# A change to a kernel

A Trainium2 kernel in raw Bass. Each change is traced through the code before it is run; then its result is given, and at the end why.

## The inputs

From the reference program:

~~~python
kernel_name = 'mk_audio_tower_d1_tok_audfeat1024_r4_abd26c'
~~~

The reference program's inputs, by name, type and shape:

~~~text
x: float32 [16, 2048, 64]
L0_tok_W: float32 [1024, 256]
L0_tok_b: float32 [256]
L0_tok_gamma: float32 [1024]
L0_tok_beta: float32 [1024]
L0_attn_W_q: float32 [512, 256]
L0_attn_W_k: float32 [512, 256]
L0_attn_W_v: float32 [256, 256]
L0_attn_W_alpha_w: float32 [512, 256]
L0_attn_W_alpha_b: float32 [512]
L0_attn_W_o: float32 [256, 256]
L0_ffn_w_red: float32 [256, 16]
L0_ffn_wg: float32 [8, 16]
L0_ffn_W1: float32 [8, 256, 512]
L0_ffn_b1: float32 [8, 512]
L0_ffn_W2: float32 [8, 512, 256]
L0_ffn_b2: float32 [8, 256]
~~~

## The kernel

This version passes the check below. Parts that the changes do not touch are left out, as marked.

~~~python
from contextlib import ExitStack
import numpy as np
import concourse.bass as bass
from concourse import mybir
F32 = mybir.dt.float32
F16 = mybir.dt.float16
I32 = mybir.dt.int32
U32 = mybir.dt.uint32
ALU = mybir.AluOpType
ACT = mybir.ActivationFunctionType
AX = mybir.AxisListType.X
P = 128
B, L, DIN = 16, 2048, 64
STRIDE, PATCH = 8, 16
GROUP = STRIDE * DIN
NG = L // STRIDE
NTOK = (L - PATCH) // STRIDE + 1
KG = GROUP // P
KC = 2 * KG
D = 256
DC = D // P
HEADS, DH = 8, 64
HD = HEADS * DH
E, FF = 8, 512
FC = FF // P
TILES = 2 * B
CH = 32
NCH = 2 * P // CH
CT = P // CH
ROWC = D + 2
SLOTS = (B * NTOK + E * (P - 1)) // P
RING = 6
ROUNDS, REST = divmod(SLOTS, RING)
LN_EPS = 1e-5
V_EPS = 1e-8
NEG = -1.0e30
OUT_OF_RANGE = 1 << 20
ROUND = 1.5 * 2 ** 23
WS = 64.0
SPAN = CH + 1
class Steps:
    def __init__(self, engine, sem, per):
        self.engine, self.sem, self.per = engine, sem, per
    def begin(self, n):
        self.base, self.done = n * self.per, 0
    def step(self, instruction):
        instruction.then_inc(self.sem, 1)
        self.done += 1
    def settle(self, hold=lambda engine, value: value):
        self.engine.wait_ge(self.sem, hold(self.engine, self.base + self.done))
    def end(self):
        assert self.done == self.per, (self.done, self.per)
def build(nc, x, tok_W, tok_b, tok_gamma, tok_beta, W_q, W_k, W_v, W_aw, W_ab, W_o,
          w_red, wg, W1, b1, W2, b2, out):
    with ExitStack() as ctx:
        def sb(name, shape, dt=F32):
            return ctx.enter_context(nc.sbuf_tensor(name, shape, dt))
        def sem(name):
            return ctx.enter_context(nc.semaphore(name))
        token_rows = nc.dram_tensor("token_rows", [B, NTOK, ROWC], F32, kind="Internal").ap()
        lam_by_chunk = nc.dram_tensor("lam_by_chunk", [B, NCH, HEADS, SPAN], F32, kind="Internal").ap()
        lam_by_head = nc.dram_tensor("lam_by_head", [B * HEADS, 2 * P], F32, kind="Internal").ap()
        out_rows = out.rearrange("b n d -> (b n) d")
        banks = ctx.enter_context(nc.psum_tensor("banks", [P, 8, 512], F32))
        rows = sb("rows", [P, TILES, ROWC])
        vo = sb("vo", [P, TILES, D])
        w1h = sb("w1h", [P, E * DC, FF], F16)
        w1l = sb("w1l", [P, E * DC, FF], F16)
        w2h = sb("w2h", [P, E * FC, D], F16)
        w2l = sb("w2l", [P, E * FC, D], F16)
        bsum = sb("bsum", [P, 2, B * HEADS])
        asum = sb("asum", [P, 2, B * HEADS])
        wrg = sb("wrg", [P, DC, E])
        ident = sb("ident", [P, P])
        shift = sb("shift", [P, P])
        corner = sb("corner", [P, P])
        ones = sb("ones", [P, P])
        before = sb("before", [P, P])
        chunk_mask = sb("chunk_mask", [P, CT, CH])
        mask4 = sb("mask4", [P, CT, HEADS])
        last_row = sb("last_row", [P, 1])
        decay_in = sb("decay_in", [P, HEADS, SPAN])
        head_state_in = sb("head_state_in", [P, 2 * P])
        one_col = sb("one_col", [P, 1])
        minus_half = sb("minus_half", [P, 1])
        plus_half = sb("plus_half", [E, 1])
        minus_veps = sb("minus_veps", [P, 1])
        colsum = sb("colsum", [P, D])
        tok_bias = sb("tok_bias", [P, D])
        alpha_bias = sb("alpha_bias", [P, HD])
        bias_hl = sb("bias_hl", [2 * E, FF + D], F16)
        minus_low = sb("minus_low", [2 * E, 1])
        pick_expert = sb("pick_expert", [2 * E, E, P], F16)
        early = sb("early", [P, 6272])
        wtok = early[:, 0:2048].rearrange("p (k d) -> p k d", k=KC)
        gT = early[:, 2048:3076].rearrange("p (k g) -> p k g", k=KG)
        xg = early[:, 3076:4100].rearrange("p (j r) -> p j r", j=2)
        q_sb = early[:, 4100:4612]
        qk = early[:, 4612:5124]
        al = early[:, 5124:5636]
        sp = early[:, 5636:6148]
        beta_wide = early[:, 4100:5124].rearrange("p (k m) -> p k m", k=KC)
        proj = sb("proj", [P, 3072])
        wqka_h = proj[:, 0:1536].bitcast(F16).rearrange("p (c o) -> p c o", c=DC)
        wqka_l = proj[:, 1536:3072].bitcast(F16).rearrange("p (c o) -> p c o", c=DC)
        wv_h = sb("wv_h", [P, DC, D], F16)
# ... lines 107 to 129 left out
        for name, cols in (("bT", 256), ("aT", 256), ("m", 257), ("ea", 256), ("eb", 256), ("r", 257), ("lam", 256)):
            late[name] = proj[:, at:at + cols]
            at += cols
        lam_slots = proj[:, at:at + NCH * SPAN].rearrange("p (c s) -> p c s", c=NCH)
        lam_tile = early[:, 0:4 * HEADS * SPAN].rearrange("p (k f) -> p k f", k=4)
        lam_head = early[:, 4 * HEADS * SPAN:4 * HEADS * SPAN + 2 * P]
        resp = sb("resp", [P, HEADS + 1, SPAN])
        wsum = sb("wsum", [P, 2, CH])
        wbd = sb("wbd", [P, 4, P])
# ... lines 139 to 146 left out
        def over(cols):
            nonlocal at
            at += cols
            assert at <= TILES * D
            return flat[:, at - cols:at]
# ... lines 152 to 201 left out
        names = """consts consts2 const_steps_p wload wraw_ready misc_in tok_w_in wsplit_hi wsplit_lo
# ... lines 203 to 207 left out
            w_in w_hi w_lo
            ba_ready gate_steps gate_exp gate_args lam_done lam_slots_done lam_out
            lam_in_0 lam_in_1 lam_in_2 lam_in_3 lam_used wsum_ready ends_ready es_ready l_ready l_copied out_ready h2_done h2_steps var2_ready rstd2_ready
            xn2_ready t2_ready t2_evac lg_ready lg_copied lg_turned lg_done lam_head_in q_done
# ... lines 212 to 215 left out
        def bank(i, n=512):
            return banks[:, i, 0:n]
        def apart(engine, value):
            if not isinstance(value, int):
                value = engine.snap(engine.to_reg(value))
            engine.wait_ge(s["consts"], 1)
            return value
        block = ctx.enter_context(nc.Block())
        @block.sync
        def _(sp_):
            for m, w in enumerate((W_q, W_k, W_aw)):
                sp_.dma_start(raw[:, 4 * m:4 * m + 4, :], w.rearrange("(o p) c -> p o c", p=P)).then_inc(s["wraw_ready"], 16)
            sp_.dma_start(raw[:, 12:14, :], W_v.rearrange("(o p) c -> p o c", p=P)).then_inc(s["wraw_ready"], 16)
            sp_.dma_start(raw[:, 14:16, :], W_o.rearrange("(o p) c -> p o c", p=P)).then_inc(s["wraw_ready"], 16)
            def load_x(b):
                if not (isinstance(b, int) and b == 0):
                    sp_.wait_ge(s["xt_ready"], 2 * b)
                    sp_.wait_ge(s["gst_done"], b)
                sp_.dma_start(xg, x[b].rearrange("(j g r) c -> g j (r c)", j=2, r=STRIDE)).then_inc(s["x_in"], 16)
            def load_expert_part(n):
                if not (isinstance(n, int) and n == 0):
                    sp_.wait_ge(s["w_lo"], 2 * n)
                sp_.dma_start(stage1[:], W1.rearrange("e (c p) f -> (e c) p f", p=P)[n]).then_inc(s["w_in"], 16)
                sp_.dma_start(stage2[:].rearrange("p (q d) -> p q d", q=2),
                              W2.rearrange("e (n q p) d -> (e n) p q d", q=2, p=P)[n]).then_inc(s["w_in"], 16)
            for t2 in range(2):
                half = slice(DIN * t2, DIN * t2 + DIN)
                sp_.dma_start(wtok[half], tok_W.rearrange("(d k t) o -> t d k o", k=KC, t=2)[t2]).then_inc(s["tok_w_in"], 16)
                sp_.dma_start(gam_raw[half, :], tok_gamma.rearrange("(d t) -> d t", t=PATCH)).then_inc(s["tok_w_in"], 16)
                sp_.dma_start(bet_raw[half, :], tok_beta.rearrange("(d t) -> d t", t=PATCH)).then_inc(s["tok_w_in"], 16)
            sp_.dma_start(tok_b_wide[:], tok_b.partition_broadcast(P)).then_inc(s["misc_in"], 16)
            sp_.dma_start(alpha_bias[:], W_ab.partition_broadcast(P)).then_inc(s["misc_in"], 16)
            sp_.dma_start(wred_sb[:], w_red.rearrange("(c p) g -> p c g", p=P)).then_inc(s["misc_in"], 16)
            sp_.dma_start(wg_sb[:], wg).then_inc(s["misc_in"], 16)
            for half in range(2):
                two = slice(E * half, E * half + E)
                sp_.dma_start(bias_in[two, 0:FF], b1).then_inc(s["misc_in"], 16)
                sp_.dma_start(bias_in[two, FF:FF + D], b2).then_inc(s["misc_in"], 16)
            load_x(0)
            load_expert_part(0)
            load_x(1)
            load_x(2)
            with sp_.Fori(3, B) as b:
                load_expert_part(b - 2)
                load_x(b)
            load_expert_part(B - 2)
            load_expert_part(B - 1)
            sp_.wait_ge(s["lam_done"], 1)
            sp_.dma_start(lam_by_head, late["lam"]).then_inc(s["lam_out"], 16)
            sp_.wait_ge(s["lam_slots_done"], 1)
            for c in range(0, NCH, 2):
                sp_.dma_start(lam_by_chunk[:, c], lam_slots[:, c, :]).then_inc(s["lam_out"], 16)
            sp_.wait_ge(s["lam_out"], 16 * (1 + NCH))
            def load_tile_decays(p, k, first=False):
                if not first:
                    sp_.wait_ge(s["lam_used"], 4 * p + k - 3)
                sp_.dma_start(lam_tile[:, k, :], lam_by_chunk[2 * p + k // 2, CT * (k % 2):CT * (k % 2) + CT]
                              .rearrange("c h s -> c (h s)").unsqueeze(1).to_broadcast([CT, CH, HEADS * SPAN])
                              ).then_inc(s[f"lam_in_{k}"], 16)
            def load_head_decays(p, first=False):
                if not first:
                    sp_.wait_ge(s["q_done"], p)
                for half in range(2):
                    sp_.dma_start(lam_head[64 * half:64 * half + 64, :],
                                  lam_by_head.rearrange("(b h) t -> b h t", h=HEADS)[2 * p + half]
                                  .unsqueeze(0).to_broadcast([NCH, HEADS, 2 * P])).then_inc(s["lam_head_in"], 16)
            for k in range(4):
                load_tile_decays(0, k, True)
            load_head_decays(0, True)
            with sp_.Fori(1, TILES // 4) as p:
                for k in range(4):
                    load_tile_decays(p, k)
                load_head_decays(p)
        @block.tensor
        def _(pe):
            mm, tr = nc.tensor.matmul, nc.tensor.transpose
            pe.wait_ge(s["consts"], 1)
            pe.wait_ge(s["wraw_ready"], 80)
            for m in range(3):
                for c in range(DC):
                    for o in range(4):
                        last = tr(bank(2 * m + c)[:, o * P:o * P + P], raw[:, 4 * m + o, c * P:c * P + P], ident[:])
                    last.then_inc(s["wload"], 1)
            for m in range(2):
                for c in range(DC):
                    for o in range(2):
                        last = tr(bank(6 + m)[:, c * D + o * P:c * D + o * P + P], raw[:, 12 + 2 * m + o, c * P:c * P + P], ident[:])
                last.then_inc(s["wload"], 1)
            pe.wait_ge(s["beta_wide_ready"], 1)
            pe.wait_ge(s["wsplit_lo"], 2)
            for k in range(KC):
                last = mm(bank(1, D), beta_wide[:, k, :], wtok[:, k, :], start=(k == 0), stop=(k == KC - 1))
            last.then_inc(s["bias_ready"], 1)
            def column_sums():
                pe.wait_ge(s["gamma_done"], 1)
                for k in range(KC):
                    last = mm(bank(4, D), ones[:], wtok[:, k, :], start=(k == 0), stop=(k == KC - 1))
                last.then_inc(s["colsum_ready"], 1)
            def transpose_router():
                pe.wait_ge(s["router_prep"], 1)
                for c in range(DC):
                    tr(banks[0:16, 5, c * P:c * P + P], wred_sb[:, c, :], ident[:])
                tr(banks[0:16, 5, D:D + E], wg_sb[:, :], ident[0:E, 0:E]).then_inc(s["router_t"], 1)
            def multiply_router():
                pe.wait_ge(s["router_weights"], 1)
                for c in range(DC):
                    last = mm(banks[:, 6, c * E:c * E + E], router_T[:, c * P:c * P + P], router_T[:, D:D + E],
                              start=True, stop=True)
                last.then_inc(s["router_mm"], 1)
            def transpose_x(b, j):
                if j == 0:
                    pe.wait_ge(s["x_in"], 16 * (b + 1))
                if isinstance(b, int) and b == 0 and j == 0:
                    pe.wait_ge(s["wsplit_lo"], 8)
                else:
                    pe.wait_ge(s["xt_evac"], 2 * b + j)
                for k in range(KG):
                    last = tr(bank(0)[:, k * P:k * P + P], xg[:, j, k * P:k * P + P], ident[:])
                last.then_inc(s["xt_ready"], 1)
# ... lines 335 to 349 left out
            def transpose_xn(b):
                if not (isinstance(b, int) and b == 0):
                    pe.wait_ge(s["xlo_done"], b)
                for j in range(2):
                    pe.wait_ge(s["xn_ready"], 2 * b + j + 1)
                    for c in range(DC):
                        last = tr(bank(1)[:, c * D + j * P:c * D + j * P + P], xn[:, j, c * P:c * P + P], ident[:])
                last.then_inc(s["xnt_ready"], 1)
            def three(dst, pairs):
                n = 3 * len(pairs)
                i = 0
                for lh, ll, rh, rl in pairs:
                    for a, c in ((lh, rh), (lh, rl), (ll, rh)):
                        last = mm(dst, a, c, start=(i == 0), stop=(i == n - 1))
                        i += 1
                return last
# ... lines 366 to 377 left out
            def project_v(b, first=False):
                if not first:
                    pe.wait_ge(s["u_done"], b)
                for o in range(DC):
                    last = three(bank(7)[:, o * D:o * D + D],
                                 [(wv_h[:, c, o * P:o * P + P], wv_l[:, c, o * P:o * P + P], xnT_h[:, c, :], xnT_l[:, c, :])
                                  for c in range(DC)])
                last.then_inc(s["vt_ready"], 1)
            def project_out(b):
                pe.wait_ge(s["vl_done"], b + 1)
                pe.wait_ge(s["q_copied"], 2 * b + 2)
                for j in range(2):
                    last = three(bank(4)[:, j * D:j * D + D],
                                 [(vT_h[:, c, j * P:j * P + P], vT_l[:, c, j * P:j * P + P], wo_h[:, c, :], wo_l[:, c, :])
                                  for c in range(DC)])
                last.then_inc(s["vo_ready"], 1)
            def step(b, first=False, ahead=2):
                if ahead >= 1:
                    tokenise(b + 1, 0)
                    if first:
                        transpose_xn(b)
                    tokenise(b + 1, 1)
                if not first:
                    project_out(b - 1)
                project(b, 0, first)
                if ahead >= 2:
                    transpose_x(b + 2, 0)
                project(b, 1, first)
                if ahead >= 2:
                    transpose_x(b + 2, 1)
                project_v(b, first)
                if ahead >= 1:
                    transpose_xn(b + 1)
            transpose_x(0, 0)
            transpose_x(0, 1)
            column_sums()
            transpose_router()
            tokenise(0, 0)
            multiply_router()
            tokenise(0, 1)
            transpose_x(1, 0)
            transpose_x(1, 1)
            step(0, first=True)
            with pe.Fori(1, B - 2) as b:
                step(b)
            step(B - 2, ahead=1)
            step(B - 1, ahead=0)
            project_out(B - 1)
            pe.wait_ge(s["sp_done"], TILES)
            pe.wait_ge(s["xt_evac"], TILES)
            pe.wait_ge(s["xlo_done"], B)
            for k, src in enumerate((bsum, asum)):
                for j in range(2):
                    last = tr(banks[:, k, j * P:j * P + P], src[:, j, :], ident[:])
            last.then_inc(s["ba_ready"], 1)
            def chunk_end(p, k):
                pe.wait_ge(s["ends_ready"], apart(pe, 4 * p + k + 1))
                if k == 0 and not (isinstance(p, int) and p == 0):
                    pe.wait_ge(s["l_copied"], p)
                last = mm(bank(4, D), ends[:, k, :], vo[:, 4 * p + k, :], start=(k == 0), stop=(k == 3))
                if k == 3:
                    last.then_inc(s["l_ready"], 1)
            def mix(p, k):
                t = 4 * p + k
                b2_, j = k // 2, k % 2
                if not (isinstance(p, int) and t < 2):
                    pe.wait_ge(s["h2_done"], t - 1)
                pe.wait_ge(s["es_ready"], t + 1)
                mm(bank(2 + k % 2, D), wbd[:, k, :], vo[:, t, :], start=True, stop=False)
                if k == 0:
                    pe.wait_ge(s["q_done"], p + 1)
                    pe.wait_ge(s["l_copied"], p + 1)
                mm(bank(2 + k % 2, D), qst[64 * b2_:64 * b2_ + 64, j * P:j * P + P], lst[64 * b2_:64 * b2_ + 64, :],
                   start=False, stop=True).then_inc(s["out_ready"], 1)
            def transpose_xn2(t, w):
                pe.wait_ge(s["xn2_ready"], t + 1)
                if not (isinstance(t, int) and t == 0):
                    pe.wait_ge(s["t2_evac"], t)
                for c in range(DC):
                    last = tr(bank(6)[:, c * P:c * P + P], xn2[:, w, c * P:c * P + P], ident[:])
                last.then_inc(s["t2_ready"], 1)
            def logits(t, w):
                pe.wait_ge(s["t2_evac"], t + 1)
                for c in range(DC):
                    last = mm(banks[0:E, 0, 0:P], wrg[:, c, :], xT2[:, w, c * P:c * P + P], start=(c == 0), stop=(c == DC - 1))
                last.then_inc(s["lg_ready"], 1)
            def turn_logits(t):
                pe.wait_ge(s["lg_copied"], apart(pe, t + 1))
                tr(banks[:, 1, 0:E], lgT, ident[0:E, 0:E]).then_inc(s["lg_turned"], 1)
            def pair(p, ahead=True):
                for k in range(4):
                    mix(p, k)
                    if ahead:
                        chunk_end(p + 1, k)
                    t = 4 * p + k
                    if not (isinstance(p, int) and t < 4):
                        turn_logits(t - 4)
                    if not (isinstance(p, int) and t < 3):
                        logits(t - 3, (k + 1) % 2)
                    if not (isinstance(p, int) and t < 2):
                        transpose_xn2(t - 2, k % 2)
# ... lines 479 to 507 left out
            def transpose_rows(i):
                pe.wait_ge(s["xd_ready"], i + 1)
                if not (isinstance(i, int) and i == 0):
                    pe.wait_ge(s["xdl_done"], i)
                for c in range(DC):
                    last = tr(bank(2)[:, c * P:c * P + P], xnD[:, c * P:c * P + P], ident[:])
                last.then_inc(s["xdt_ready"], 1)
            def expert_of(i):
                return pe.value_load(sloti[0:1, bass.ds(i, 1)], min_val=0, max_val=E - 1)
            def up(i, e):
                pe.wait_ge(s["xdl_done"], i + 1)
                if not (isinstance(i, int) and i == 0):
                    pe.wait_ge(s["gelu_done"], i)
                for c in range(DC):
                    for x_, w in ((xh, w1h), (xh, w1l), (xl, w1h)):
                        mm(bank(0), x_[:, c, :], w[:, bass.ds(e * DC + c, 1), :].rearrange("p a b -> p (a b)"),
                           start=(c == 0 and w is w1h and x_ is xh), stop=False)
                mm(bank(0), pick_expert[:, bass.ds(e, 1), :].rearrange("p a b -> p (a b)"), bias_hl[:, 0:FF],
                   start=False, stop=True).then_inc(s["m1_ready"], 1)
            def transpose_gelu(i, w):
                pe.wait_ge(s["gelu_done"], i + 1)
                if not (isinstance(i, int) and i < 2):
                    pe.wait_ge(s["g_done"], i - 1)
                for f in range(FC):
                    last = tr(bank(4 + w)[:, f * P:f * P + P], gel[:, f * P:f * P + P], ident[:])
                last.then_inc(s["gt_ready"], 1)
            def down(i, w, e):
                pe.wait_ge(s["g_done"], i + 1)
                if not (isinstance(i, int) and i == 0):
                    pe.wait_ge(s["y_steps"], i)
                for f in range(FC):
                    for a, w_ in ((gh, w2h), (gh, w2l), (gl, w2h)):
                        mm(bank(3, D), a[:, w, f, :], w_[:, bass.ds(e * FC + f, 1), :].rearrange("p a b -> p (a b)"),
                           start=(f == 0 and w_ is w2h and a is gh), stop=False)
                mm(bank(3, D), pick_expert[:, bass.ds(e, 1), :].rearrange("p a b -> p (a b)"), bias_hl[:, FF:FF + D],
                   start=False, stop=True).then_inc(s["m2_ready"], 1)
# ... lines 544 to 570 left out
        def _(act):
# ... lines 572 to 584 left out
            def keep_xT(b, j):
                act.wait_ge(s["xt_ready"], 2 * b + j + 1)
                if not (isinstance(b, int) and b == 0):
                    act.wait_ge(s["tok_done"], 2 * b)
                af(gT[:, :, j * P:j * P + P], bank(0).rearrange("p (k g) -> p k g", k=KG), ACT.Copy).then_inc(s["xt_evac"], 1)
            def split_xn(b):
                act.wait_ge(s["xnt_ready"], b + 1)
                if not (isinstance(b, int) and b == 0):
                    act.wait_ge(s["vt_ready"], b)
                af(xnT_h[:].rearrange("p c t -> p (c t)"), bank(1), ACT.Copy).then_inc(s["xhi_done"], 1)
            def copy_q(b, j, first=False):
                act.wait_ge(s["q_ready"], 2 * b + j + 1)
                if not (first and j == 0):
                    act.wait_ge(s["qk_done"], 2 * b + j)
                af(q_sb, bank(4), ACT.Copy).then_inc(s["q_copied"], 1)
            def log_part(b, j, first=False):
                t = 2 * b + j
                steps.begin(t)
                act.wait_ge(s["al_copied"], t + 1)
                if not (first and j == 0):
                    act.wait_ge(s["sp_done"], t)
                steps.step(af(sp, al, ACT.Abs))
                steps.settle()
                steps.step(af(sp, sp, ACT.Exp, scale=-1.0))
                steps.settle()
                steps.end()
                af(sp, sp, ACT.Ln, bias=one_col[:]).then_inc(s["ln_done"], 1)
            def split_v(b):
                act.wait_ge(s["u_done"], b + 1)
                if not (isinstance(b, int) and b == 0):
                    act.wait_ge(s["vo_ready"], b)
                af(vT_h[:].rearrange("p c t -> p (c t)"), u[:].rearrange("p c t -> p (c t)"), ACT.Identity,
                   bias=minus_veps[:]).then_inc(s["vh_done"], 1)
            def keep_vo(b):
                act.wait_ge(s["vo_ready"], b + 1)
                if isinstance(b, int) and b == 0:
                    act.wait_ge(s["wsplit_lo"], 8)
                af(vo[:, bass.ds(2 * b, 2), :].rearrange("p t d -> p (t d)"), bank(4), ACT.Copy,
                   scale=1.0 / WS).then_inc(s["vo_copied"], 1)
            def split_expert(n):
                act.wait_ge(s["w_in"], 32 * n + 32)
                af(w1h[:, n, :], stage1[:], ACT.Copy).then_inc(s["w_hi"], 1)
                af(w2h[:, bass.ds(2 * n, 2), :].rearrange("p q d -> p (q d)"), stage2[:], ACT.Copy).then_inc(s["w_hi"], 1)
            def step(b, first=False, ahead=2):
                if not first:
                    split_v(b - 1)
                    keep_vo(b - 1)
                copy_q(b, 0, first)
                log_part(b, 0, first)
                if ahead >= 2:
                    keep_xT(b + 2, 0)
                copy_q(b, 1)
                if ahead >= 2:
                    keep_xT(b + 2, 1)
                log_part(b, 1)
                split_expert(b)
                if ahead >= 1:
                    split_xn(b + 1)
            for j in range(2):
                keep_xT(0, j)
            for j in range(2):
                keep_xT(1, j)
            split_xn(0)
            step(0, first=True)
            with act.Fori(1, B - 2) as b:
                step(b)
            step(B - 2, ahead=1)
            step(B - 1, ahead=0)
            split_v(B - 1)
            keep_vo(B - 1)
            act.wait_ge(s["gate_args"], 1)
            af(late["ea"], late["ea"], ACT.Exp).then_inc(s["gate_exp"], 1)
            act.wait_ge(s["gate_args"], 2)
            af(late["eb"], late["eb"], ACT.Exp).then_inc(s["gate_exp"], 1)
            act.wait_ge(s["lam_slots_done"], 1)
            for c in range(1, NCH, 2):
                act.dma_start(lam_by_chunk[:, c], lam_slots[:, c, :]).then_inc(s["lam_out"], 16)
            def keep_ends(p):
                act.wait_ge(s["l_ready"], p + 1)
                if not (isinstance(p, int) and p == 0):
                    act.wait_ge(s["out_ready"], 4 * p)
                af(lst[:], bank(4, D), ACT.Copy).then_inc(s["l_copied"], 1)
            def keep_xT2(t, w):
                act.wait_ge(s["t2_ready"], t + 1)
                if not (isinstance(t, int) and t < 2):
                    act.wait_ge(s["lg_ready"], t - 1)
                af(xT2[:, w, :], bank(6, D), ACT.Copy).then_inc(s["t2_evac"], 1)
            def keep_logits(t):
                act.wait_ge(s["lg_ready"], t + 1)
                af(lgT, banks[0:E, 0, 0:P], ACT.Copy).then_inc(s["lg_copied"], 1)
            def collect_logits(t):
                act.wait_ge(s["lg_turned"], t + 1)
                af(lg[:, bass.ds(t, 1), :].rearrange("p a e -> p (a e)"), banks[:, 1, 0:E], ACT.Copy).then_inc(s["lg_done"], 1)
            def store_rows(b, j):
                act.wait_ge(s["row_done"], 2 * b + j + 1)
                n = min(P, NTOK - j * P)
                act.dma_start(token_rows[b, j * P:j * P + n], rows[0:n, bass.ds(2 * b + j, 1), :].rearrange("p a b -> p (a b)")
                              ).then_inc(s["table_in"], 16)
            keep_ends(0)
            for k in range(2, 4):
                if k == 3:
                    keep_logits(0)
                keep_xT2(k - 2, k % 2)
                store_rows(0, k % 2)
            with act.Fori(1, TILES // 4) as p:
                keep_ends(p)
                for k in range(4):
                    collect_logits(4 * p + k - 4)
                    keep_logits(4 * p + k - 3)
                    keep_xT2(4 * p + k - 2, k % 2)
                    store_rows(2 * p - 1 if k < 2 else 2 * p, k % 2)
            for k in range(2):
                collect_logits(TILES - 4 + k)
                keep_logits(TILES - 3 + k)
                keep_xT2(TILES - 2 + k, k)
                store_rows(B - 1, k)
            collect_logits(TILES - 2)
            keep_logits(TILES - 1)
            collect_logits(TILES - 1)
            act.wait_ge(s["r_args"], 1)
            af(t8.rearrange("p t e -> p (t e)"), t8.rearrange("p t e -> p (t e)"), ACT.Exp).then_inc(s["r_exp"], 1)
            def split_rows(i):
                act.wait_ge(s["xdt_ready"], i + 1)
                if not (isinstance(i, int) and i == 0):
                    act.wait_ge(s["m1_ready"], i)
                af(xh.rearrange("p c t -> p (c t)"), bank(2, D), ACT.Copy).then_inc(s["xdh_done"], 1)
            def gelu(i):
                act.wait_ge(s["m1_ready"], i + 1)
                if not (isinstance(i, int) and i == 0):
                    act.wait_ge(s["gt_ready"], i)
                af(gel, bank(0), ACT.Gelu).then_inc(s["gelu_done"], 1)
            def split_gelu(i, w):
                act.wait_ge(s["gt_ready"], i + 1)
                if not (isinstance(i, int) and i < 2):
                    act.wait_ge(s["m2_ready"], i - 1)
                af(gh[:, w].rearrange("p f t -> p (f t)"), bank(4 + w), ACT.Copy).then_inc(s["gh_done"], 1)
            def slots(g, count=RING, first=False, last=False):
                for w in range(count):
                    i = RING * g + w
                    if not (last and w == count - 1):
                        split_rows(i + 1)
                    gelu(i)
                    if not (first and w == 0):
                        split_gelu(i - 1, (w - 1) % 2)
# ... lines 729 to 735 left out
        def _(dve):
            tt, ts, stt = nc.vector.tensor_tensor, nc.vector.tensor_scalar, nc.vector.scalar_tensor_tensor
            copy, reduce, scan = nc.vector.tensor_copy, nc.vector.tensor_reduce, nc.vector.tensor_tensor_scan
            def wide(ap, shape):
                return ap.unsqueeze(2).to_broadcast(shape)
            def repeated(ap, shape):
                return ap.unsqueeze(1).to_broadcast(shape)
            def weights_lo(n, dst):
                dve.wait_ge(s["wsplit_hi"], n + 1)
                hi, lo = dst
                stt(lo, bank(n), WS, hi, ALU.mult, ALU.subtract).then_inc(s["wsplit_lo"], 1)
# ... lines 747 to 778 left out
            def prologue_rest():
                dve.wait_ge(s["router_t"], 1)
                copy(router_T, banks[0:16, 5, 0:D + E]).then_inc(s["router_weights"], 1)
                copy(colsum[:], bank(4, D))
                dve.wait_ge(s["bias_split"], 1)
                stt(bias_hl[:], bias_hi, minus_low[:], bias_in, ALU.mult, ALU.add).then_inc(s["bias_done"], 1)
                dve.wait_ge(s["router_mm"], 1)
                copy(wrg[:].rearrange("p c e -> p (c e)"), banks[:, 6, 0:DC * E]).then_inc(s["tokprep"], 1)
                dve.wait_ge(s["bias_done"], 1)
                dve.wait_ge(s["tokprep"], 1)
# ... lines 789 to 836 left out
            def split_xn(b):
                dve.wait_ge(s["xhi_done"], b + 1)
                if not (isinstance(b, int) and b == 0):
                    dve.wait_ge(s["vt_ready"], b)
                tt(xnT_l[:].rearrange("p c t -> p (c t)"), bank(1), xnT_h[:].rearrange("p c t -> p (c t)"),
                   ALU.subtract).then_inc(s["xlo_done"], 1)
            def gate_b_products(b, j):
                t = 2 * b + j
                dve.wait_ge(s["k_ready"], t + 1)
                dve.wait_ge(s["q_copied"], t + 1)
                stt(qk, bank(5), DH ** -0.5 / (WS * WS), q_sb, ALU.mult, ALU.mult).then_inc(s["qk_done"], 1)
            def gate_b(b, j):
                dve.wait_ge(s["qk_done"], 2 * b + j + 1)
                reduce(bsum[:, j, bass.ds(b * HEADS, HEADS)], qk.rearrange("p (h d) -> p h d", h=HEADS), AX, ALU.add)
            def alpha(b, j, first=False):
                t = 2 * b + j
                dve.wait_ge(s["al_ready"], t + 1)
                if not (first and j == 0):
                    dve.wait_ge(s["sp_done"], t)
                stt(al, bank(6), 1.0 / WS, alpha_bias[:], ALU.mult, ALU.add).then_inc(s["al_copied"], 1)
            def gate_a_terms(b, j):
                t = 2 * b + j
                ssteps.begin(t)
                dve.wait_ge(s["ln_done"], t + 1)
                dve.wait_ge(s["al_copied"], t + 1)
                ssteps.step(stt(al, al, 0.0, sp, ALU.max, ALU.add))
            def gate_a_sum(b, j):
                ssteps.settle()
                ssteps.end()
                reduce(asum[:, j, bass.ds(b * HEADS, HEADS)], al.rearrange("p (h d) -> p h d", h=HEADS), AX,
                       ALU.add).then_inc(s["sp_done"], 1)
            flat_u = u[:].rearrange("p c t -> p (c t)")
            def guard_v(b):
                usteps.begin(b)
                dve.wait_ge(s["vt_ready"], b + 1)
                if not (isinstance(b, int) and b == 0):
                    dve.wait_ge(s["vh_done"], b)
                usteps.step(ts(flat_u, bank(7), 0.0, 2 * V_EPS, ALU.is_ge, ALU.mult))
                usteps.settle()
                usteps.end()
                stt(flat_u, bank(7), 1.0 / WS, flat_u, ALU.mult, ALU.add).then_inc(s["u_done"], 1)
            def split_v(b):
                dve.wait_ge(s["vh_done"], b + 1)
                dve.wait_ge(s["u_done"], b + 1)
                if not (isinstance(b, int) and b == 0):
                    dve.wait_ge(s["vo_ready"], b)
                stt(vT_l[:].rearrange("p c t -> p (c t)"), flat_u, V_EPS, vT_h[:].rearrange("p c t -> p (c t)"),
                    ALU.subtract, ALU.subtract).then_inc(s["vl_done"], 1)
            def step(b, first=False, ahead=2):
                if not first:
                    split_v(b - 1)
                nothing = lambda: None
                old = (lambda: gate_b(b - 1, 1), lambda: gate_a_terms(b - 1, 1), lambda: gate_a_sum(b - 1, 1))
                if first:
                    old = (nothing,) * 3
                new = (lambda: alpha(b, 0, first), lambda: gate_b_products(b, 0))
                if ahead >= 1:
                    normalise(b + 1, 0, (old[0], nothing, old[1]))
                    normalise(b + 1, 1, (old[2], new[0], new[1]))
                else:
                    for work in old + new:
                        work()
                if ahead >= 2:
                    group_stats(b + 2)
                gate_b(b, 0)
                gate_a_terms(b, 0)
                gate_a_sum(b, 0)
                alpha(b, 1)
                gate_b_products(b, 1)
                guard_v(b)
                if ahead >= 1:
                    split_xn(b + 1)
            group_stats(0)
            prologue_rest()
            normalise(0, 0)
            normalise(0, 1)
            group_stats(1)
            split_xn(0)
            step(0, first=True)
            with dve.Fori(1, B - 2) as b:
                step(b)
            step(B - 2, ahead=1)
            step(B - 1, ahead=0)
            gate_a_terms(B - 1, 1)
            gate_a_sum(B - 1, 1)
            gate_b(B - 1, 1)
            split_v(B - 1)
            T = 2 * P
            gate = Steps(dve, s["gate_steps"], 10)
            gate.begin(0)
            dve.wait_ge(s["ba_ready"], 1)
            dve.wait_ge(s["tok_done"], TILES)
            dve.wait_ge(s["al_ready"], TILES)
            gate.step(copy(late["bT"], bank(0, T)))
            gate.step(ts(late["aT"], bank(1, T), -1.0, None, ALU.mult))
            gate.step(nc.vector.memset(late["m"][:, 0:1], NEG))
            gate.step(nc.vector.memset(late["r"][:, 0:1], 0.0))
            gate.step(nc.vector.memset(lam_slots[:, :, 0:1], 0.0))
            gate.settle()
            gate.step(scan(late["m"][:, 1:T + 1], late["aT"], late["bT"], NEG, ALU.add, ALU.max))
            gate.settle()
            gate.step(tt(late["ea"], late["aT"], late["m"][:, 0:T], ALU.add))
            gate.settle()
            tt(late["ea"], late["ea"], late["m"][:, 1:T + 1], ALU.subtract).then_inc(s["gate_args"], 1)
            tt(late["eb"], late["bT"], late["m"][:, 1:T + 1], ALU.subtract).then_inc(s["gate_args"], 1)
            dve.wait_ge(s["gate_exp"], 2)
            gate.step(scan(late["r"][:, 1:T + 1], late["ea"], late["eb"], 0.0, ALU.mult, ALU.add))
            gate.settle()
            gate.step(nc.vector.reciprocal(late["bT"], late["r"][:, 1:T + 1]))
            gate.step(tt(late["ea"], late["ea"], late["r"][:, 0:T], ALU.mult))
            gate.settle()
            gate.end()
            tt(late["lam"], late["ea"], late["bT"], ALU.mult).then_inc(s["lam_done"], 1)
            tt(lam_slots[:, :, 1:SPAN], late["ea"].rearrange("p (c s) -> p c s", c=NCH),
               late["bT"].rearrange("p (c s) -> p c s", c=NCH), ALU.mult).then_inc(s["lam_slots_done"], 1)
            hsteps = Steps(dve, s["h2_steps"], 3)
            class Chunk:
                def __init__(self, p, k):
                    self.p, self.k, self.t = p, k, 4 * p + k
                    self.first = isinstance(p, int) and p == 0
                def scan(self):
                    if not (isinstance(self.t, int) and self.t == 0):
                        dve.wait_ge(s["ends_ready"], self.t)
                    dve.wait_ge(s[f"lam_in_{self.k}"], 16 * self.p + 16)
                    scan(resp[:, 0:HEADS, :].rearrange("p h s -> p (h s)"), decay_in[:].rearrange("p h s -> p (h s)"),
                         lam_tile[:, self.k, :], 0.0, ALU.add, ALU.mult).then_inc(s["lam_used"], 1)
                def sum_heads(self):
                    dve.wait_ge(s["lam_used"], self.t + 1)
                    if not (isinstance(self.t, int) and self.t < 2):
                        dve.wait_ge(s["es_ready"], self.t - 1)
                    reduce(wsum[:, self.k % 2], resp[:, :, 1:SPAN].rearrange("p h s -> p s h"), AX,
                           ALU.add).then_inc(s["wsum_ready"], 1)
                def keep_ends(self):
                    k = self.k
                    col = 64 * (k // 2) + CH * (k % 2)
                    end = resp[:, 0:HEADS, CH:SPAN].rearrange("p h s -> p (h s)")
                    stt(ends[:, k, col:col + CH].rearrange("p (c h) -> p c h", c=CT), repeated(end, [P, CT, HEADS]),
                        last_row[:], mask4[:], ALU.add, ALU.mult).then_inc(s["ends_ready"], 1)
                def spread(self):
                    dve.wait_ge(s["wsum_ready"], self.t + 1)
                    tt(wbd[:, self.k, :].rearrange("p (c s) -> p c s", c=CT), repeated(wsum[:, self.k % 2], [P, CT, CH]),
                       chunk_mask[:], ALU.mult).then_inc(s["es_ready"], 1)
            def head_decays(p):
                dve.wait_ge(s["lam_head_in"], 32 * p + 32)
                scan(qst[:], head_state_in[:], lam_head, 0.0, ALU.add, ALU.mult).then_inc(s["q_done"], 1)
            def normalise2(t, k):
                row = rows[:, bass.ds(t, 1), :].rearrange("p a b -> p (a b)")
                stats = sm[:, 2 * (k % 2):2 * (k % 2) + 2]
                dve.wait_ge(s["rstd2_ready"], t + 1)
                if not (isinstance(t, int) and t < 2):
                    dve.wait_ge(s["t2_ready"], t - 1)
                ts(xn2[:, k % 2, :], row[:, 0:D], stats[:, 0:1], stats[:, 1:2], ALU.subtract,
                   ALU.mult).then_inc(s["xn2_ready"], 1)
                copy(row[:, D:D + 2], stats).then_inc(s["row_done"], 1)
            def slot(p, k, left):
                t = 4 * p + k
                coming = Chunk(p + 1, k + 1) if k < 3 else Chunk(p + 2, 0)
                if left < 5:
                    coming = None
                hsteps.begin(t)
                row = rows[:, bass.ds(t, 1), :].rearrange("p a b -> p (a b)")
                stats = sm[:, 2 * (k % 2):2 * (k % 2) + 2]
                mean, rstd = stats[:, 0:1], stats[:, 1:2]
                if coming:
                    coming.scan()
                dve.wait_ge(s["out_ready"], t + 1)
                tt(row[:, 0:D], bank(2 + k % 2, D), row[:, 0:D], ALU.add).then_inc(s["h2_done"], 1)
                if left >= 4 and k == 3:
                    head_decays(p + 1)
                if not (isinstance(p, int) and t == 0):
                    normalise2(t - 1, (k + 1) % 2)
                if coming:
                    coming.sum_heads()
                dve.wait_ge(s["h2_done"], apart(dve, t + 1))
                hsteps.step(nc.vector.bn_stats(lst6[:], row[:, 0:D]))
                if coming:
                    coming.keep_ends()
                hsteps.settle(apart)
                hsteps.step(nc.vector.bn_aggr(stats, lst6[:]))
                if left >= 4:
                    Chunk(p + 1, k).spread()
                hsteps.settle()
                hsteps.step(ts(rstd, rstd, LN_EPS, None, ALU.add))
                hsteps.end()
            def pair(p, left=TILES):
                for k in range(4):
                    slot(p, k, left - k)
            dve.wait_ge(s["consts2"], 1)
            head_decays(0)
            for t in range(5):
                chunk = Chunk(t // 4, t % 4)
                chunk.scan()
                chunk.sum_heads()
                if t == 4:
                    dve.wait_ge(s["l_ready"], 1)
                chunk.keep_ends()
                if t < 4:
                    chunk.spread()
            pair(0)
            with dve.Fori(1, 6) as p:
                pair(p)
            pair(6, left=7)
            pair(7, left=3)
            normalise2(TILES - 1, 1)
            T8 = [P, TILES, E]
            r = Steps(dve, s["r_steps"], 45)
            r.begin(0)
            dve.wait_ge(s["lg_done"], TILES)
            r.step(nc.vector.memset(zer, 0.0))
            r.settle()
            r.step(reduce(mx, lg, AX, ALU.max))
            r.settle()
            tt(t8, lg, wide(mx, T8), ALU.subtract).then_inc(s["r_args"], 1)
            r.step(tt(oh, lg, wide(mx, T8), ALU.is_ge))
            r.settle()
            r.step(tt(oh, oh, repeated(rank_w[:], T8), ALU.mult))
            r.settle()
            r.step(reduce(mw, oh, AX, ALU.max))
            r.settle()
            r.step(tt(oh, repeated(rank_w[:], T8), wide(mw, T8), ALU.is_equal))
            r.settle()
            tt(oh, oh, wide(valid[:], T8), ALU.mult).then_inc(s["oh_ready"], 1)
            dve.wait_ge(s["r_exp"], 1)
            r.step(reduce(sumexp, t8, AX, ALU.add))
            r.settle()
            r.step(nc.vector.reciprocal(score, sumexp))
            r.settle()
            r.step(copy(score_parts[:, 0], score))
            r.settle()
            r.step(tt(score_parts[:, 1], score, score_parts[:, 0], ALU.subtract))
            dve.wait_ge(s["counts"], 1)
            r.step(copy(tot.rearrange("p t e -> p (t e)"), bank(1, TILES * E)))
            r.settle()
            for e in range(E):
                r.step(scan(cum[:, :, e], tot[:, :, e], zer[:, 0:TILES], 0.0, ALU.add, ALU.add))
            r.settle()
            r.step(tt(t8, cum, tot, ALU.subtract))
            over_thr = lg.rearrange("p t e -> p (t e)").rearrange("p (e t) -> p e t", e=E)
            r.step(tt(over_thr, wide(cum[:, TILES - 1, :], [P, E, 32]), repeated(thr[:], [P, E, 32]), ALU.is_gt))
            r.settle()
            r.step(reduce(ntile, over_thr, AX, ALU.add))
            r.settle()
            r.step(scan(tend, ntile, zer[:, 0:E], 0.0, ALU.add, ALU.add))
            r.settle()
# ... lines 1081 to 1101 left out
            TS = [P, TILES, SLOTS]
# ... lines 1103 to 1135 left out
            def norm_rows(i, w, g):
                dve.wait_ge(s[f"row_in_{w}"], 16 * g + 16)
                if not (isinstance(i, int) and i == 0):
                    dve.wait_ge(s["xdt_ready"], i)
                ts(xnD, xr[:, w, 0:D], xr[:, w, D:D + 1], xr[:, w, D + 1:D + 2], ALU.subtract,
                   ALU.mult).then_inc(s["xd_ready"], 1)
            def split_rows(i):
                dve.wait_ge(s["xdh_done"], i + 1)
                if not (isinstance(i, int) and i == 0):
                    dve.wait_ge(s["m1_ready"], i)
                tt(xl.rearrange("p c t -> p (c t)"), bank(2, D), xh.rearrange("p c t -> p (c t)"),
                   ALU.subtract).then_inc(s["xdl_done"], 1)
            def split_gelu(i, w):
                dve.wait_ge(s["gh_done"], i + 1)
                if not (isinstance(i, int) and i < 2):
                    dve.wait_ge(s["m2_ready"], i - 1)
                tt(gl[:, w].rearrange("p f t -> p (f t)"), bank(4 + w), gh[:, w].rearrange("p f t -> p (f t)"),
                   ALU.subtract).then_inc(s["g_done"], 1)
            def finish(i, w, g):
                dve.wait_ge(s["m2_ready"], i + 1)
                if not (isinstance(i, int) and i < RING):
                    dve.wait_ge(s[f"y_out_{w}"], 16 * g)
                stt(yo[:, w, :], bank(3, D), slot_score[:, bass.ds(i, 1)], xr[:, w, 0:D], ALU.mult,
                    ALU.add).then_inc(s["y_steps"], 1)
                copy(ring_ids[:, w, :], slot_ids[:, bass.ds(i, 1), :].rearrange("p a v -> p (a v)")).then_inc(s["y_done"], 1)
# ... lines 1161 to 1182 left out
        def _(pool):
# ... lines 1184 to 1186 left out
            made.begin(0)
            def clear(ap, value=0.0):
                made.step(g.memset(ap, value))
            def select(ap, pattern, base, cm, op, fill):
                made.settle()
                made.step(g.affine_select(out=ap, in_=ap, pattern=pattern, compare_op=op, fill=fill, base=base,
                                          channel_multiplier=cm))
            NE, GE = ALU.not_equal, ALU.is_ge
            for ap in (ident, shift, corner):
                clear(ap[:])
            select(ident[:], [[-1, P]], 0, 1, NE, 1.0)
            select(shift[:], [[-1, P]], -1, 1, NE, 1.0)
            for ap in (ones, one_col):
                clear(ap[:], 1.0)
            clear(minus_half[:], -0.5)
            clear(plus_half[:], 0.5)
# ... lines 1203 to 1208 left out
            ptt(wg_norm[:, 1:2], wg_norm[:, 0:1], plus_half[:], ALU.pow).then_inc(s["router_root"], 1)
            for ap in (chunk_mask, mask4, last_row, decay_in, resp, pad_pos,
                       head_state_in, wsum, pick_expert, ends):
                clear(ap[:])
            for ap in (before, valid):
                clear(ap[:], 1.0)
            for e in range(E):
                clear(rank_w[:, e:e + 1], float(E - e))
            select(before[:], [[1, P]], -1, -1, GE, 0.0)
            for half in range(2):
                select(pick_expert[:], [[-1, E], [0, P]], -E * half, 1, NE, 1.0)
            for q in range(CT):
                quad = slice(CH * q, CH * q + CH)
                clear(chunk_mask[quad, q, :], 1.0)
                clear(mask4[quad, q, :], 1.0)
                select(last_row[quad, :], [[0, 1]], -(CH - 1), 1, NE, 1.0)
                select(decay_in[quad], [[0, HEADS], [-1, SPAN]], 1, 1, NE, -1.0)
                select(decay_in[quad], [[0, HEADS], [-1, SPAN]], 2, 1, NE, 1.0)
                select(resp[quad, HEADS, :], [[-1, SPAN]], 1, 1, NE, float(HEADS))
            made.settle()
            for q in range(2):
                half = head_state_in[64 * q:64 * q + 64, CH::CH]
                clear(half, 1.0)
                select(half, [[-HEADS, NCH - 1]], 0, 1, GE, 0.0)
                select(half, [[HEADS, NCH - 1]], HEADS - 1, -1, GE, 0.0)
            select(valid[:], [[0, B], [1, 2]], -P, 1, NE, 0.0)
            select(pad_pos[:], [[0, B], [1, 2]], -P, 1, NE, float(OUT_OF_RANGE))
# ... lines 1236 to 1255 left out
            def roots(b, j):
                t = 2 * b + j
                for n, (src, dst) in enumerate(((4, 5), (7, 8))):
                    pool.wait_ge(s["var_ready"], 2 * t + n + 1)
                    ptt(sm[:, dst:dst + 1], sm[:, src:src + 1], minus_half[:], ALU.pow).then_inc(s["rstd_ready"], 1)
            def expert_lo(n):
                pool.wait_ge(s["w_hi"], apart(pool, 2 * n + 1))
                ptt(w1l[:, n, :], stage1[:], w1h[:, n, :], ALU.subtract).then_inc(s["w_lo"], 1)
                pool.wait_ge(s["w_hi"], apart(pool, 2 * n + 2))
                two = lambda w: w[:, bass.ds(2 * n, 2), :].rearrange("p q d -> p (q d)")
                ptt(two(w2l), stage2[:], two(w2h), ALU.subtract).then_inc(s["w_lo"], 1)
# ... lines 1267 to 1273 left out
            def root2(t, w):
                pool.wait_ge(s["h2_steps"], 3 * t + 3)
                ptt(sm[:, 2 * w + 1:2 * w + 2], sm[:, 2 * w + 1:2 * w + 2], minus_half[:], ALU.pow).then_inc(s["rstd2_ready"], 1)
# ... lines 1277 to 1279 left out
            TS = [P, TILES, SLOTS]
# ... lines 1281 to 1283 left out
            def load(w, ids):
                pool.indirect_dma_start(xr[:, w, :], None, token_rows.rearrange("b n c -> (b n) c"),
                                        bass.IndirectOffsetOnAxis(ap=ids.bitcast(U32), axis=0),
                                        bounds_check=B * NTOK - 1, oob_is_err=False).then_inc(s[f"row_in_{w}"], 16)
            def store(i, w):
                pool.wait_ge(s["y_done"], apart(pool, i + 1))
                pool.indirect_dma_start(out_rows, bass.IndirectOffsetOnAxis(ap=ring_ids[:, w, 0:1].bitcast(U32), axis=0),
                                        yo[:, w, :], None, bounds_check=B * NTOK - 1,
                                        oob_is_err=False).then_inc(s[f"y_out_{w}"], 16)
# ... lines 1293 to 1306 left out
def kernel(x, L0_tok_W, L0_tok_b, L0_tok_gamma, L0_tok_beta, L0_attn_W_q, L0_attn_W_k, L0_attn_W_v,
# ... lines 1308 to 1317 left out
    for name, value in given.items():
        a = np.ascontiguousarray(value)
        arrays["in_" + name] = a
        args.append(nc.dram_tensor("in_" + name, a.shape, mybir.dt.from_np(a.dtype), kind="ExternalInput").ap())
    args.append(nc.dram_tensor("out", (B, NTOK, D), F32, kind="ExternalOutput").ap())
# ... lines 1323 to 1325 left out
~~~

## The check

Each version is built for the chip and then run in the instruction-level simulator with its race detector on. The run must end, and the outputs must be finite and agree with the reference within bounds. A version can fail by a data race, a semaphore race, a deadlock, NaN or inf, wrong values, a read of memory that it has not written, or a refusal by the build. The simulator fills memory that was never written with NaN and refuses most reads of bytes that still belong to an earlier tile.

## Change 1, to the kernel above

~~~diff
--- before.py
+++ after.py
@@ -58,7 +58,7 @@
         def sem(name):
             return ctx.enter_context(nc.semaphore(name))
         token_rows = nc.dram_tensor("token_rows", [B, NTOK, ROWC], F32, kind="Internal").ap()
-        lam_by_chunk = nc.dram_tensor("lam_by_chunk", [B, NCH, HEADS, SPAN], F32, kind="Internal").ap()
+        lam_by_chunk = nc.dram_tensor("lam_by_chunk", [NCH, B, HEADS, SPAN], F32, kind="Internal").ap()
         lam_by_head = nc.dram_tensor("lam_by_head", [B * HEADS, 2 * P], F32, kind="Internal").ap()
         out_rows = out.rearrange("b n d -> (b n) d")
         banks = ctx.enter_context(nc.psum_tensor("banks", [P, 8, 512], F32))
@@ -263,13 +263,12 @@
             sp_.wait_ge(s["lam_done"], 1)
             sp_.dma_start(lam_by_head, late["lam"]).then_inc(s["lam_out"], 16)
             sp_.wait_ge(s["lam_slots_done"], 1)
-            for c in range(0, NCH, 2):
-                sp_.dma_start(lam_by_chunk[:, c], lam_slots[:, c, :]).then_inc(s["lam_out"], 16)
-            sp_.wait_ge(s["lam_out"], 16 * (1 + NCH))
+            sp_.dma_start(lam_by_chunk.rearrange("c b h s -> (b h) c s"), lam_slots).then_inc(s["lam_out"], 16)
+            sp_.wait_ge(s["lam_out"], 32)
             def load_tile_decays(p, k, first=False):
                 if not first:
                     sp_.wait_ge(s["lam_used"], 4 * p + k - 3)
-                sp_.dma_start(lam_tile[:, k, :], lam_by_chunk[2 * p + k // 2, CT * (k % 2):CT * (k % 2) + CT]
+                sp_.dma_start(lam_tile[:, k, :], lam_by_chunk[CT * (k % 2):CT * (k % 2) + CT, 2 * p + k // 2]
                               .rearrange("c h s -> c (h s)").unsqueeze(1).to_broadcast([CT, CH, HEADS * SPAN])
                               ).then_inc(s[f"lam_in_{k}"], 16)
             def load_head_decays(p, first=False):
@@ -422,7 +421,6 @@
                 step(b)
             step(B - 2, ahead=1)
             step(B - 1, ahead=0)
-            project_out(B - 1)
             pe.wait_ge(s["sp_done"], TILES)
             pe.wait_ge(s["xt_evac"], TILES)
             pe.wait_ge(s["xlo_done"], B)
@@ -430,6 +428,7 @@
                 for j in range(2):
                     last = tr(banks[:, k, j * P:j * P + P], src[:, j, :], ident[:])
             last.then_inc(s["ba_ready"], 1)
+            project_out(B - 1)
             def chunk_end(p, k):
                 pe.wait_ge(s["ends_ready"], apart(pe, 4 * p + k + 1))
                 if k == 0 and not (isinstance(p, int) and p == 0):
@@ -656,9 +655,6 @@
             af(late["ea"], late["ea"], ACT.Exp).then_inc(s["gate_exp"], 1)
             act.wait_ge(s["gate_args"], 2)
             af(late["eb"], late["eb"], ACT.Exp).then_inc(s["gate_exp"], 1)
-            act.wait_ge(s["lam_slots_done"], 1)
-            for c in range(1, NCH, 2):
-                act.dma_start(lam_by_chunk[:, c], lam_slots[:, c, :]).then_inc(s["lam_out"], 16)
             def keep_ends(p):
                 act.wait_ge(s["l_ready"], p + 1)
                 if not (isinstance(p, int) and p == 0):
@@ -1022,7 +1018,6 @@
                 for k in range(4):
                     slot(p, k, left - k)
             dve.wait_ge(s["consts2"], 1)
-            head_decays(0)
             for t in range(5):
                 chunk = Chunk(t // 4, t % 4)
                 chunk.scan()
@@ -1032,6 +1027,8 @@
                 chunk.keep_ends()
                 if t < 4:
                     chunk.spread()
+                if t == 3:
+                    head_decays(0)
             pair(0)
             with dve.Fori(1, 6) as p:
                 pair(p)
~~~

### Trace

1. The hunks, in order.
 a. `lam_by_chunk` changes from `[B, NCH, HEADS, SPAN]` to `[NCH, B, HEADS, SPAN]`, that is [8, 16, 8, 33]; it is in DRAM.
 b. On sync, four slot DMAs become one, and the wait on `lam_out` goes from 144 to 32. `load_tile_decays` swaps its two indices.
 c. On the tensor engine, `project_out(B - 1)` moves from before the waits and the transposes of `bsum` and `asum` to after them. It touches bank 4, banks 0 and 1, `vl_done`, `q_copied`, `vo_ready` and `ba_ready`.
 d. On the scalar engine, the wait on `lam_slots_done` and four DMAs with `lam_out` go.
 e. On the vector engine, `head_decays(0)` moves from before the five-chunk loop to the end of its trip t = 3. It touches `qst`, `lam_head`, `lam_head_in` and `q_done`.

2. Hunk a and the store of hunk b. Does `lam_by_chunk.rearrange("c b h s -> (b h) c s")` give a legal shape? The strides in elements are c 4224, b 264, h 33, s 1. Since 8 × 33 = 264, b and h merge into one dim of 128 with step 33. The result is [128, 8, 33], and `lam_slots` is `[P, NCH, SPAN]` = [128, 8, 33]. Partition is dim 0 on the SBUF side, and later dims step within the row. Each run is 33 contiguous floats and every destination element is named once. Row b*HEADS + h agrees with the column order of `bsum[:, j, bass.ds(b * HEADS, HEADS)]` after its transpose. The shape closes.

3. The tile load. For p = 0, k = 0 it reads `[0:4, 0]`; for p = 0, k = 3 it reads `[4:8, 1]`; for p = 7, k = 3 it reads `[4:8, 15]`. Each slice is [4, 8, 33], and h and s still merge to 264. After `unsqueeze(1)` and the broadcast it is [4, 32, 264], which is 128 rows for `lam_tile[:, k, :]`. The old index was batch 2p + k//2 with chunks 4(k%2) onward, so the same values are fetched. No index leaves its range.

4. The `lam_out` count. Increments left: 16 from `lam_by_head` and 16 from the single slot DMA, so the total is 32. The printed scalar-engine DMAs are gone with their wait. `sp_.wait_ge(s["lam_out"], 32)` is the full sum of both DMAs. The Trainium skill's DMA page warns that an intermediate value on a shared semaphore says nothing about which DMA landed; here only the full total is waited for, so both have landed.
 The slot DMA reads `lam_slots` after `lam_slots_done` reaches 1. That increment is on the product writing columns 1 to 32. Column 0 is the memset counted in `gate_steps` and settled before the first scan. Both writes precede the read.

5. Hunk d, what the removed wait protected. `act.wait_ge(s["lam_slots_done"], 1)` stood ahead of `keep_ends(0)`. That function waits for `l_ready` ≥ 1, from `chunk_end`, which needs `ends_ready`. The vector engine issues those after the slot products, so the later scalar work is still behind them. This removal closes.

6. Hunk e. Sync issues `load_tile_decays(0, k)` for k = 0 to 3 and `load_head_decays(0, True)` with no wait in between. On trip t = 3 the vector engine waits for `lam_in_3` ≥ 16, then for `lam_head_in` ≥ 32, which are two 16s for the two halves. Does trip t = 4 hang? It needs `lam_in_0` ≥ 32, from `load_tile_decays(1, 0)`, which waits for `lam_used` ≥ 4 + 0 − 3 = 1; chunk 0 gave that. `l_ready` ≥ 1 needs `chunk_end` for k = 0 to 3 with `ends_ready` up to 4; these come from trips 0 to 3, all ahead of trip 4. `chunk_end` has no wait on `q_done`; only `mix` has, at k == 0. The calls to `chunk_end(0, k)` are not printed, but `q_done` now rises before trip 4, while the old wait for `l_ready` was at the same place. `load_head_decays(1)` waits for `q_done` ≥ 1, and sync reaches it after the tile loads of p = 1; `load_tile_decays(1, 3)` needs `lam_used` ≥ 4, reached at trip 3. No cycle is seen, and the scan's operands `qst` and `lam_head` are apart from those of the chunk neighbours.

7. Hunk c, bank 4 and progress. `project_out(B - 1)` still waits `vl_done` ≥ 16 and `q_copied` ≥ 32. `keep_vo(B - 1)` on the scalar engine waits for `vo_ready` ≥ 16, and only after it come the `gate_args` waits. The vector engine waits `ba_ready` before the gates, and the transposes need nothing from `project_out(B - 1)`. So there is no cycle. The first `chunk_end` writes bank 4 after `ends_ready`, which follows `gate_exp`, which the scalar engine issues behind `keep_vo(B - 1)`. The evacuation is before that overwrite. The gate writes go to `proj`, columns 0 onward, which hold `wqka_h` and `wqka_l`; the vector engine waits `al_ready` ≥ 32 there. Where `wo_h` and `vT_h` live is in lines left out, so nothing is said of them.

8. Hunk c, the sources of the transposes. What covers the last writes of `bsum` and `asum`? The tensor engine now runs, right after `step(B - 1, ahead=0)`:
 `pe.wait_ge(s["sp_done"], TILES)`, `pe.wait_ge(s["xt_evac"], TILES)`, `pe.wait_ge(s["xlo_done"], B)`, then `tr(... src[:, j, :], ident[:])` with `src` = `bsum` first.
 The vector engine's tail is `gate_a_terms(B - 1, 1)`, `gate_a_sum(B - 1, 1)`, `gate_b(B - 1, 1)`, `split_v(B - 1)`.
 `gate_a_sum(15, 1)` carries the 32nd `sp_done` increment. `gate_b(15, 1)` comes after it and writes `bsum[:, 1, 120:128]` with a `reduce` that carries no semaphore.

9. Is some other wait behind `gate_b(15, 1)`? `xt_evac` ≥ 32 comes from the scalar engine's `keep_xT`, long before. `xlo_done` ≥ 16 comes from `split_xn(15)`, issued in step 14. The waits in `project_v(15)` are on `u_done` ≥ 15, from step 14. The earlier calls in step 15 include `project_out(14)` with `vl_done` ≥ 15, which is at the head of vector step 15. None of them is after the tail's `gate_b`. Lines of `project` are left out, but its waits are for its own operands and banks, and the first printed signal after `gate_b(15, 1)` is `vl_done` = 16 from `split_v(15)`.
 Before the change, `project_out(B - 1)` opened with `pe.wait_ge(s["vl_done"], b + 1)` = 16 ahead of the transposes. That wait carried the order for `bsum`. It now stands after them.

10. The other batches do not have this fault: in `normalise(b + 1, ...)` `old[0]`, the `gate_b`, is listed before `old[2]`, the `gate_a_sum`, and `gate_b(b, 0)` precedes `gate_a_sum(b, 0)`. Only the tail has the reverse order. So `tr(banks[:, 0, 128:256], bsum[:, 1, :], ...)` reads columns 120 to 127 of the second half while the reduce that writes them may be in flight. The engines are independent and synchronise only through semaphores, as the Trainium skill's architecture page says.

11. Weighing. The layout change, the counts and the moved scan close. The unordered pair, the vector reduce of `gate_b(15, 1)` writing `bsum` and the tensor transpose reading it, has no ordering on any schedule. If the transpose comes first, those columns are also unwritten and NaN could follow into bank 0; but the access pair itself is the race to be reported first. The forecast is a data race on `bsum`.

Verdict before the run: it fails with a data race (chance of passing: 4 in 100).

### Result

The version failed with a data race.

~~~text
RaceCondition: Single-core race (core 0)
READ(bsum) without proper synchronization with prior op WRITE(bsum) which is DVE instruction #664, but this READ is only synchronized with DVE instructions through #663.
Prior Instruction I-3946 : DVE TensorReduce wait:S[qk_done]>=32 out=[dt.float32@bsum_set+248:[[256, 128], [1, 8]]] in=[dt.float32@early_set+4612:[[6272, 128], [64, 8], [1, 64]]] op=AluOpType.add axis=AxisListType.X 
Current Instruction I-707 :  PE Matmult out=[dt.float32@banks_set+128:[[4096, 128], [1, 128]]] in=[dt.float32@ident_set:[[128, 128], [1, 128]], dt.float32@bsum_set+128:[[256, 128], [1, 128]]] start_tensor_calc=True stop_tensor_calc=True is_transpose=True tile_size=(128, 128) tile_position=(0, 0) 
~~~

## Trying a fix

Steps 8 and 9 found this: DVE #664 is `gate_b(B - 1, 1)` (`qk_done` >= 32, `bsum_set+248`, that is 128 + 120). `sp_done` covers only through #663, `gate_a_sum(B - 1, 1)`. Putting `gate_b` first makes `sp_done` cover it and keeps the earlier transposes.

~~~diff
--- before.py
+++ after.py
@@ -914,7 +914,7 @@
             step(B - 2, ahead=1)
             step(B - 1, ahead=0)
+            gate_b(B - 1, 1)
             gate_a_terms(B - 1, 1)
             gate_a_sum(B - 1, 1)
-            gate_b(B - 1, 1)
             split_v(B - 1)
             T = 2 * P
~~~

The 32nd `sp_done` increment now follows the last `bsum` reduce, in the order the other batches use. No count changes, and `gate_b` waits only for `qk_done` from step 15, so no cycle arises. Later overwrites still follow `gate_exp`, behind `keep_vo(B - 1)` and `vo_ready`. The remaining risk is a second fault in the single slot DMA or the moved `head_decays(0)`, or an alias in lines left out; both moves traced clean, so a pass is expected. Chance of passing: 91 in 100.

The patched version passed the check.

The pass confirms that the patch cures the race in the simulator; it was not run on a chip. The change is kept whole, and the last `sp_done` now waits behind one more reduce. No other printed place needs mending. The forecast's "Later overwrites still follow `gate_exp`" is too wide: `copy(late["bT"], bank(0, T))` precedes `gate_exp` and rests on `ba_ready`, `tok_done` and `al_ready`.

## Why change 1 failed

For a reader on another engine, a write without an increment is covered only by a later signal of its own engine. Before the change that signal was `vl_done` = 16, awaited by `project_out(B - 1)` ahead of the transposes. The Trainium skill's PSUM page calls the VectorE queue strict FIFO, so an `sp_done` increment behind the reduce covers it. A chip could be harmed as well: the transpose could read stale columns (not run).

The trace in hindsight. The forecast was right, and by the true cause. Steps 8 and 9 decided it, and both hold. Step 9 set aside the unseen waits of `project`, and step 7 left `wo_h` and `vT_h` open; the message settles the first, and the pass of the patched version shows no simulator fault from the second. The same pass bears out the traced layout, counts and moved scan together, though no run tested any of them alone.

To carry over. When a call that begins with a semaphore wait is moved later on its engine, list the earlier reads and writes that conflict with the instructions now ahead of the wait and that the wait also covered. Check that, for each of them, some wait left in front counts a signal ordered after it.
